# A change to a kernel

A Trainium2 kernel in raw Bass. Each change is traced through the code before it is run; then its result is given, and at the end why.

## The inputs

From the reference program:

~~~python
kernel_name = 'mk_macaron_d2_jaxref_r8_2c658b'
~~~

The reference program's inputs, by name, type and shape:

~~~text
L0_attn_x: float32 [8, 512, 128]
L0_attn_ln_gamma: float32 [128]
L0_attn_ln_beta: float32 [128]
L0_attn_in_proj_w: float32 [128, 512]
L0_attn_conv_w: float32 [256, 4]
L0_attn_conv_b: float32 [256]
L0_attn_x_proj_w: float32 [256, 40]
L0_attn_dt_proj_w: float32 [8, 256]
L0_attn_dt_proj_b: float32 [256]
L0_attn_A_log: float32 [256, 16]
L0_attn_D: float32 [256]
L0_attn_out_proj_w: float32 [256, 128]
L0_attn_glu_w: float32 [128, 256]
L0_attn_glu_b: float32 [256]
L0_ffn_W_gate: float32 [128, 8]
L0_ffn_W1: float32 [8, 128, 512]
L0_ffn_b1: float32 [8, 512]
L0_ffn_W2: float32 [8, 512, 128]
L0_ffn_b2: float32 [8, 128]
L1_attn_Wqkv: float32 [384, 128]
L1_attn_bqkv: float32 [384]
L1_attn_Wout: float32 [128, 128]
L1_attn_bout: float32 [128]
L1_ffn_w1s: float32 [128, 512]
L1_ffn_w2s: float32 [128, 512]
L1_ffn_w3s: float32 [512, 128]
L1_ffn_W1: float32 [8, 128, 512]
L1_ffn_W2: float32 [8, 128, 512]
L1_ffn_W3: float32 [8, 512, 128]
L1_ffn_Wg: float32 [128, 8]
~~~

## The kernel

This version passes the check below. Parts that the changes do not touch are left out, as marked.

~~~python
from contextlib import ExitStack
import numpy as np
import concourse.bass as bass
from concourse import mybir
F32 = mybir.dt.float32
F32R = mybir.dt.float32r
ALU = mybir.AluOpType
ACT = mybir.ActivationFunctionType
AX = mybir.AxisListType
NSEQ, SEQ, D = 8, 512, 128
P = 128
NT = SEQ // P
EPS = 1e-5
E = 8
HID = 512
HC = HID // P
INNER, NST, RANK, TAPS = 256, 16, 8, 4
NH = INNER // P
# ... lines 19 to 50 left out
def ln_tiles(sb, tag=""):
# ... lines 52 to 62 left out
def root(eng, T, eps):
    return eng.activation(T["sd"][:], T["mv"][:, :, 1], ACT.Sqrt, bias=eps[:, 0:1])
def normed(eng, T, dst, src):
    for k in range(NT):
        x = eng.tensor_scalar(dst[:, k, :], src[:, k, :], T["mv"][:, k, 0:1], T["rs"][:, k:k + 1], ALU.subtract, ALU.mult)
    return x
def transposes(eng, out, src, ident):
    for k in range(NT):
        x = eng.transpose(out[:, k * P:(k + 1) * P], src[:, k, :], ident[:])
    return x
def three(eng, out, ahi, alo, bhi, blo):
    eng.matmul(out, ahi, bhi, start=True, stop=False)
    eng.matmul(out, ahi, blo, start=False, stop=False)
    return eng.matmul(out, alo, bhi, start=False, stop=True)
def consts(nc, S, sb):
    C = dict(ident=sb("ident", [P, P]), eps=sb("eps", [P, 1]), one=sb("one", [P, 1]), pow2=sb("pow2", [P, E]))
    zeroed = S.count("ident_zeroed")
    def pool(eng):
        eng.memset(C["ident"][:], 0.0).then_inc(zeroed.sem)
        eng.wait_ge(zeroed.sem, zeroed.at(0))
        eng.affine_select(out=C["ident"][:], in_=C["ident"][:], compare_op=ALU.not_equal, fill=1.0,
                          base=0, pattern=[[-1, P]], channel_multiplier=1)
        eng.memset(C["one"][:], 1.0)
        eng.memset(C["eps"][:], EPS)
        for e in range(E):
            eng.memset(C["pow2"][:, e:e + 1], float(1 << (E - 1 - e)))
    with nc.Block() as block:
        block.gpsimd(pool)
    return C
def ffn0_weights(a):
    return dict(up=lambda e: a["L0_ffn_W1"][e], down=lambda e: a["L0_ffn_W2"][e].rearrange("(c p) d -> p c d", p=P),
                gate=a["L0_ffn_W_gate"], b1=a["L0_ffn_b1"].rearrange("e (c p) -> (e c) p", p=P), b2=a["L0_ffn_b2"])
class Bank:
    def __init__(self, psum):
        self.psum, self.free = psum, None
    def wait(self, eng):
        if self.free is not None:
            eng.wait_ge(*self.free)
class Side:
    def __init__(self, eng, pieces, places, back=-1):
        self.eng, self.pieces, self.places, self.back, self.begun = eng, pieces, places, back, {}
    def step(self, v):
        s, j = divmod(v, E * HC)
        s -= self.back
        if 0 <= s < NSEQ:
            if s not in self.begun:
                self.begun[s] = self.pieces(self.eng, s)
            for _ in range(self.places.count(j)):
                next(self.begun[s], None)
def weave(*parts):
    slot, live = min(first for first, _ in parts), list(parts)
    while live:
        for part in list(live):
            if slot >= part[0] and next(part[1], "end") == "end":
                live.remove(part)
        slot += 1
def ffn0_up(nc, S, sb, w, raw):
    W = dict(up_hi=sb("up_hi", [P, E, HID], F32R), up_lo=sb("up_lo", [P, E, HID], F32R), dn=sb("dn", [P, E, HC, D]), wg=sb("wg", [P, E]),
             b1=sb("b1", [P, E, HC]), b1_rows=sb("b1_rows", [E * HC, P]), b2=sb("b2", [E, D]))
    W["small"] = S.dma("f0_small_loaded", 1, ("wg", "b1", "b2"))
    W["raw_ld"] = [S.dma(f"f0_raw{r}_loaded", 2) for r in range(4)]
    W["dn_ld"] = [S.dma(f"f0_down{e}_loaded") for e in range(E)]
    W["split"] = S.count("f0_weights_split", E, ("hi", "lo"))
    W["b1_T"], W["b1_at"] = S.count("f0_b1_turned"), S.count("f0_b1_ready")
    split, raw_ld = W["split"], W["raw_ld"]
    def sync_small(eng):
        eng.dma_start(W["wg"][:], w["gate"]).then_inc(W["small"].sem, 16)
        eng.dma_start(W["b1_rows"][:], w["b1"]).then_inc(W["small"].sem, 16)
        eng.dma_start(W["b2"][:], w["b2"]).then_inc(W["small"].sem, 16)
    def sync_experts(eng):
        for e in range(E):
            if e >= 4:
                eng.wait_ge(split.sem, split.at(e - 4, "lo"))
            eng.dma_start(raw[e % 4][:], w["up"](e)).then_inc(raw_ld[e % 4].sem, 16)
            eng.dma_start(W["dn"][:, e, :, :], w["down"](e)).then_inc(W["dn_ld"][e].sem, 16)
    def pool(eng):
        for e in range(E):
            eng.wait_ge(raw_ld[e % 4].sem, raw_ld[e % 4].at(e // 4))
            eng.tensor_copy(W["up_hi"][:, e, :], raw[e % 4][:]).then_inc(split.sem)
            eng.wait_ge(split.sem, split.at(e, "hi"))
# ... lines 143 to 149 stand in the diff
    xn, xT = sb("xn" + tag, [P, NT, D]), sb("xT" + tag, [P, SEQ])
    xT_hi = [sb(f"xT_hi{p}" + tag, [P, SEQ], F32R) for p in range(2)]
    xT_lo = [sb(f"xT_lo{p}" + tag, [P, SEQ], F32R) for p in range(2)]
    lg, top = sb("lg" + tag, [P, NT, E]), sb("top" + tag, [P, NT, 8])
    sel, ex, den = sb("sel" + tag, [P, NT, E]), sb("ex" + tag, [P, NT, E]), sb("den" + tag, [P, NT])
    mk = [sb(f"mk{p}" + tag, [P, NT, E]) for p in range(2)]
    mkT = sb("mkT" + tag, [E, SEQ])
    hf = [sb(f"hf{r}" + tag, [P, SEQ]) for r in range(NR)]
    n = "f0" + tag
    pd = S.count(n + "_prep_dve", NSEQ, ("stats", "mv", "rs", "out", "lo", "lg", "top", "sel", "sub", "pick", "sum", "rec", "mk"))
    pa = S.count(n + "_prep_act", NSEQ, ("sd", "xT", "hi", "exp"))
    pp = S.count(n + "_prep_pe", NSEQ, ("T", "gate"))
    up_done, relu, y_done = S.count(n + "_up_done", END), S.count(n + "_relu_done", END), S.count(n + "_down_done", END)
# ... lines 163 to 169 stand in the diff
        XB.wait(eng)
        transposes(eng, XB.psum, xn, C["ident"]).then_inc(pp.sem)
        XB.free = (pd.sem, pd.at(s, "lo"))
        yield
        eng.wait_ge(pa.sem, pa.at(s, "xT"))
        if s == 0:
            eng.wait_ge(W["small"].sem, W["small"].at(0, "b2"))
        XB.wait(eng)
        for k in range(NT):
            x = eng.matmul(XB.psum[:, k * E:(k + 1) * E], xT[:, k * P:(k + 1) * P], W["wg"][:], start=True, stop=True)
        x.then_inc(pp.sem)
        XB.free = (pd.sem, pd.at(s, "lg"))
        yield
    def prep_act(eng, s):
        q = s % 2
        eng.wait_ge(pd.sem, pd.at(s, "mv"))
        root(eng, T, C["eps"]).then_inc(pa.sem)
        yield
        if s >= 1:
            eng.wait_ge(pp.sem, pp.at(s - 1, "gate"))
        eng.wait_ge(pp.sem, pp.at(s, "T"))
        eng.copy(xT[:], XB.psum[:]).then_inc(pa.sem)
        yield
        if s >= 2:
            eng.wait_ge(up_done.sem, up_done.at((s - 1) * NJ - 1))
        eng.copy(xT_hi[q][:], XB.psum[:]).then_inc(pa.sem)
        yield
        eng.wait_ge(pd.sem, pd.at(s, "sub"))
        eng.activation(ex[:], lg[:], ACT.Exp).then_inc(pa.sem)
        yield
    def prep_dve(eng, s):
        q = s % 2
        eng.wait_ge(*x_ready(s))
        bn_stats(eng, T, x_at(s)).then_inc(pd.sem)
        yield
        eng.wait_ge(pd.sem, pd.at(s, "stats"))
        bn_mean(eng, T).then_inc(pd.sem)
        yield
        eng.wait_ge(pa.sem, pa.at(s, "sd"))
        eng.reciprocal(T["rs"][:], T["sd"][:]).then_inc(pd.sem)
        yield
        if s >= 1:
            eng.wait_ge(pp.sem, pp.at(s - 1, "T"))
        eng.wait_ge(pd.sem, pd.at(s, "rs"))
        normed(eng, T, xn, x_at(s)).then_inc(pd.sem)
        yield
        eng.wait_ge(pa.sem, pa.at(s, "hi"))
        eng.tensor_tensor(xT_lo[q][:], XB.psum[:], xT_hi[q][:].bitcast(F32), ALU.subtract).then_inc(pd.sem)
        yield
        eng.wait_ge(pp.sem, pp.at(s, "gate"))
        eng.tensor_copy(lg[:], XB.psum[:, 0:NT * E].rearrange("p (k e) -> p k e", e=E)).then_inc(pd.sem)
        yield
        eng.wait_ge(pd.sem, pd.at(s, "lg"))
        eng.memset(T["tick"][:], 0.0)
        for k in range(NT):
            x = eng.max(top[:, k, :], lg[:, k, :])
        x.then_inc(pd.sem)
        yield
        second, first = top[:, :, 1:2].to_broadcast([P, NT, E]), top[:, :, 0:1].to_broadcast([P, NT, E])
        eng.wait_ge(pd.sem, pd.at(s, "top"))
        eng.tensor_tensor(sel[:], lg[:], second, ALU.is_ge).then_inc(pd.sem)
        yield
        eng.wait_ge(pd.sem, pd.at(s, "sel"))
        eng.tensor_tensor(lg[:], lg[:], first, ALU.subtract).then_inc(pd.sem)
        yield
        eng.wait_ge(pa.sem, pa.at(s, "exp"))
        eng.tensor_tensor(ex[:], ex[:], sel[:], ALU.mult).then_inc(pd.sem)
        yield
        eng.wait_ge(pd.sem, pd.at(s, "pick"))
        eng.reduce_sum(den[:], ex[:], AX.X).then_inc(pd.sem)
        yield
        eng.wait_ge(pd.sem, pd.at(s, "sum"))
        eng.reciprocal(den[:], den[:]).then_inc(pd.sem)
        yield
        eng.wait_ge(pd.sem, pd.at(s, "rec"))
        eng.scalar_tensor_tensor(mk[q][:], ex[:], 0.5 / E, den[:, :, None].to_broadcast([P, NT, E]), ALU.mult, ALU.mult).then_inc(pd.sem)
        yield
    def pe(eng):
        side = Side(eng, prep_pe, PREP_PE)
        for v in SLOTS:
            if 0 <= v < END:
                s, j = divmod(v, NJ)
                e, c = divmod(j, HC)
                H, h, q = HB[hbank(v)], slice(c * P, (c + 1) * P), s % 2
                if j == 0:
                    eng.wait_ge(pd.sem, pd.at(s, "lo"))
                if s == 0 and c == 0:
                    eng.wait_ge(W["split"].sem, W["split"].at(e, "lo"))
                H.wait(eng)
                three(eng, H.psum[:], W["up_hi"][:, e, h], W["up_lo"][:, e, h], xT_hi[q][:], xT_lo[q][:]).then_inc(up_done.sem)
                H.free = (relu.sem, relu.at(v))
            if LEAD <= v < END + LEAD:
                J = v - LEAD
                s, j = divmod(J, NJ)
                e, c = divmod(j, HC)
                Y, r = YB[ybank(J // HC)], J % NR
                if s == 0 and c == 0:
                    eng.wait_ge(W["dn_ld"][e].sem, W["dn_ld"][e].at(0))
                if c == 0:
                    Y.wait(eng)
                eng.wait_ge(relu.sem, relu.at(J))
                for k in range(NT):
                    t = slice(k * P, (k + 1) * P)
                    x = eng.matmul(Y.psum[:, t], hf[r][:, t], W["dn"][:, e, c, :], start=c == 0 and k == 0, stop=c == HC - 1 and k == NT - 1, skip_group_check=True)
                x.then_inc(y_done.sem)
                if c == HC - 1:
                    Y.free = (acc_done.sem, acc_done.at(J // HC))
            s, j = divmod(v, NJ)
            if 0 <= s < NSEQ and j == 2:
                eng.wait_ge(pd.sem, pd.at(s, "mk"))
                XB.wait(eng)
                for k in range(NT):
                    x = eng.transpose(XB.psum[0:E, k * P:(k + 1) * P], mk[s % 2][:, k, :], C["ident"][:])
                x.then_inc(bias_p.sem)
                XB.free = (bias_a.sem, bias_a.at(s))
            if 0 <= s < NSEQ and j == 4:
                XB.wait(eng)
                for k in range(NT):
                    x = eng.matmul(XB.psum[:, k * P:(k + 1) * P], mkT[:, k * P:(k + 1) * P], W["b2"][:], start=True, stop=True)
                x.then_inc(bias_p.sem)
                XB.free = (bias_d.sem, bias_d.at(s))
            side.step(v)
            yield
    def act(eng):
        side = Side(eng, prep_act, PREP_ACT)
        for v in SLOTS:
            s, j = divmod(v, NJ)
            if 0 <= v < END:
                e, c = divmod(j, HC)
                if v == 0:
                    eng.wait_ge(W["b1_at"].sem, W["b1_at"].at(0))
                if v >= NR:
                    eng.wait_ge(y_done.sem, y_done.at(v - NR))
                eng.wait_ge(up_done.sem, up_done.at(v))
                eng.activation(hf[v % NR][:], HB[hbank(v)].psum[:], ACT.Relu, bias=W["b1"][:, e, c:c + 1]).then_inc(relu.sem)
                if j == 3:
                    if s >= 1:
                        eng.wait_ge(bias_p.sem, bias_p.at(s - 1, "mm"))
                    eng.wait_ge(bias_p.sem, bias_p.at(s, "T"))
                    eng.copy(mkT[:], XB.psum[0:E, :]).then_inc(bias_a.sem)
            side.step(v)
            yield
# ... lines 312 to 318 stand in the diff
                q = s % 2
                if c == HC - 1:
                    eng.wait_ge(y_done.sem, y_done.at(J))
                    if e == 0:
                        eng.wait_ge(pd.sem, pd.at(s, "mk"))
                        eng.wait_ge(*acc_ready(s))
                    elif e == 1:
                        eng.wait_ge(bias_d.sem, bias_d.at(s))
                    else:
                        eng.wait_ge(acc_done.sem, acc_done.at(s * E + e - 1))
                    Y = YB[ybank(J // HC)].psum
                    for k in range(NT):
                        x = eng.scalar_tensor_tensor(acc[q][:, k, :], Y[:, k * P:(k + 1) * P], mk[q][:, k, e:e + 1], acc[q][:, k, :], ALU.mult, ALU.add)
                    x.then_inc(acc_done.sem)
                if j == HC:
                    eng.wait_ge(bias_p.sem, bias_p.at(s, "mm"))
                    eng.wait_ge(acc_done.sem, acc_done.at(s * E))
                    eng.tensor_tensor(acc[q][:], acc[q][:], XB.psum[:].rearrange("p (k d) -> p k d", d=D), ALU.add).then_inc(bias_d.sem)
            side.step(v)
            yield
    def x_read(s):
        return pd.sem, pd.at(s, "out")
    def done(s):
        return acc_done.sem, acc_done.at(s * E + E - 1)
    return dict(pe=pe, act=act, dve=dve, x_read=x_read, done=done, slots=SLOTS)
def mamba(S, C, sb, a, x_at, x_ready, o, o_free, rows_dram, da, da_free, PD, PH, XM):
    NJ, RA, RP, RB = NST * NH, 4, 3, 3
    END, LAG = NSEQ * NJ, 2
    XW = RANK + 2 * NST
    def two(name, shape):
        return [sb(name + str(p) + "_m", shape) for p in range(2)]
    T = ln_tiles(sb, "_m")
    w_in, w_x = sb("w_in", [P, 2 * INNER]), sb("w_x", [P, NH, XW])
    w_dt2, w_out = sb("w_dt2", [RANK, INNER]), sb("w_out", [P, NH, D])
    w_glu, b_glu, ones = sb("w_glu", [P, 2 * D]), sb("b_glu", [1, 2 * D]), sb("ones", [1, P], F32R)
    ones_f, b_hi, b_lo = sb("ones_f", [1, P]), sb("b_hi", [1, 2 * D], F32R), sb("b_lo", [1, 2 * D], F32R)
    rows, cols = sb("rows", [8, P]), sb("cols", [P, 8])
    a_neg, conv_w, cv = sb("a_neg", [P, NH, NST]), sb("conv_w", [P, NH, TAPS]), [sb(f"cv{h}", [P, SEQ]) for h in range(NH)]
    tap = sb("tap", [P, SEQ])
    xn, xm, skip = sb("xn_m", [P, NT, D]), sb("xm_m", [P, NT, D]), two("skip", [P, NT, D])
    hT, xi = sb("hT", [P, SEQ]), sb("xi", [P, NH, TAPS - 1 + SEQ])
    u, sz = two("u", [P, NH, SEQ]), two("sz", [P, NH, SEQ])
    xdb = sb("xdb", [XW, SEQ])
    dt, du = two("dt", [P, NH, SEQ]), two("du", [P, NH, SEQ])
    ph = [sb(f"ph{r}", [P, SEQ]) for r in range(RP)]
    bt = [sb(f"bt{r}", [P, SEQ]) for r in range(RB)]
    ct = [sb(f"ct{r}", [P, SEQ]) for r in range(RB)]
    y = two("y", [P, NH, SEQ])
    gT, sg = sb("gT", [P, SEQ]), sb("sg", [P, NT, D])
    GAM, BET, CB, DV, DB = 0, 1, 2, 4, 6
    vec_ld, mat_ld = S.dma("m_vectors_loaded", 5), S.dma("m_weights_loaded", 8)
    zeroed = S.count("m_zeroed", 1, ("ones", "one_r", "xi", "b_hi", "b_lo"))
    rows_T, a_exp = S.count("m_rows_turned"), S.count("m_a_exp")
    ready = S.count("m_consts_ready", 1, ("cols", "a"))
    pd = S.count("m_prep_dve", NSEQ, ("stats", "mv", "rs", "out", "skip", "stats2", "mv2", "rs2", "out2", "h", "sp0", "du0", "sp1", "du1"))
    pa = S.count("m_prep_act", NSEQ, ("sd", "sd2", "e0", "e1", "e2", "e3", "u0", "u1", "x", "v0", "a0", "x0", "v1", "a1", "x1", "l0", "l1"))
    pp = S.count("m_prep_pe", NSEQ, ("T", "in0", "in1", "in2", "in3", "x", "dt0", "dt1"))
    pm = S.count("m_prep_tap", NSEQ, ("m01", "m11", "m02", "m12", "m03", "m13"))
    pc = S.count("m_prep_pool", NSEQ, ("t00", "t10", "t01", "t11", "t02", "t12", "t03", "t13"))
    kept = S.dma("m_rows_kept", NSEQ)
    b_ld, c_ld = [S.dma(f"m_b{r}_spread", END) for r in range(RB)], [S.dma(f"m_c{r}_spread", END) for r in range(RB)]
    da_done, db_done = S.count("m_decay_done", END), S.count("m_db_done", END)
    hs_done, ph_done, ys_done = S.count("m_scan_done", END), S.count("m_ph_done", END), S.count("m_ysum_done", NSEQ * (NJ - NH))
    td = S.count("m_tail_dve", NSEQ, ("yd0", "yd1", "y20", "y21", "go0", "go1", "fin"))
    tp, ta = S.count("m_tail_pe", NSEQ, ("op", "gl0", "gl1")), S.count("m_tail_act", NSEQ, ("gT", "sg0", "sg1"))
    PREP_PE = (14, 16, 17, 18, 19, 25, 27, 28)
    PREP_ACT = (10, 12, 17, 18, 19, 20, 24, 24, 26, 28, 28, 28, 29, 29, 29, 29, 29)
    PREP_DVE = (9, 9, 11, 11, 11, 11, 11, 13, 13, 15, 30, 30, 30, 30)
    PREP_POOL = (19, 19, 20, 20, 21, 21, 22, 22)
    TAIL_PE, TAIL_ACT, TAIL_DVE = (3, 5, 7), (4, 6, 8), (1, 1, 2, 2, 6, 8, 8)
    SLOTS = range(-NJ, END + 10)
    def row(ap):
        return ap.rearrange("(h p) -> h p", p=P)
    def sync_weights(eng):
        eng.dma_start(rows[GAM:GAM + 1, :], row(a["L0_attn_ln_gamma"])).then_inc(vec_ld.sem, 16)
        eng.dma_start(rows[BET:BET + 1, :], row(a["L0_attn_ln_beta"])).then_inc(vec_ld.sem, 16)
        eng.dma_start(rows[CB:CB + 2, :], row(a["L0_attn_conv_b"])).then_inc(vec_ld.sem, 16)
        eng.dma_start(rows[DV:DV + 2, :], row(a["L0_attn_D"])).then_inc(vec_ld.sem, 16)
        eng.dma_start(rows[DB:DB + 2, :], row(a["L0_attn_dt_proj_b"])).then_inc(vec_ld.sem, 16)
        eng.dma_start(w_in[:], a["L0_attn_in_proj_w"]).then_inc(mat_ld.sem, 16)
# ... lines 399 to 407 left out
    def sync(eng):
        for v in SLOTS:
            s, j = divmod(v, NJ)
# ... lines 411 to 414 left out
            if v % NH == 0 and 0 <= N < END // NH:
# ... lines 416 to 421 left out
            if v % NH == 1 and 0 <= N < END // NH:
# ... lines 423 to 426 left out
    def pool(eng):
# ... lines 428 to 436 left out
        for v in SLOTS:
            if 0 <= v - LAG < END and (v - LAG) % NJ >= NH:
# ... lines 439 to 455 left out
    def prep_pe(eng, s):
# ... lines 457 to 459 left out
        transposes(eng, XM.psum, xm, C["ident"]).then_inc(pp.sem)
# ... lines 461 to 481 left out
    def prep_act(eng, s):
        q = s % 2
        eng.wait_ge(pd.sem, pd.at(s, "mv"))
        root(eng, T, C["eps"]).then_inc(pa.sem)
        yield
        eng.wait_ge(pd.sem, pd.at(s, "mv2"))
        root(eng, T, C["eps"]).then_inc(pa.sem)
# ... lines 489 to 514 left out
        for h in range(NH):
            if s >= 2 and h == 0:
                eng.wait_ge(db_done.sem, db_done.at((s - 1) * NJ - 1))
# ... lines 518 to 526 left out
        for h in range(NH):
            eng.wait_ge(pa.sem, pa.at(s, f"x{h}"))
            eng.activation(du[q][:, h, :], du[q][:, h, :], ACT.Ln, bias=C["one"][:, 0:1]).then_inc(pa.sem)
            yield
    def prep_dve(eng, s):
        q = s % 2
        eng.wait_ge(*x_ready(s))
        bn_stats(eng, T, x_at(s)).then_inc(pd.sem)
# ... lines 535 to 542 left out
        normed(eng, T, xn, x_at(s)).then_inc(pd.sem)
        yield
        eng.wait_ge(pd.sem, pd.at(s, "out"))
        eng.tensor_tensor(skip[q][:], x_at(s)[:], xn[:], ALU.add).then_inc(pd.sem)
# ... lines 547 to 592 left out
    G = XM.psum[:].rearrange("p (k c) -> p k c", k=2)
    def tail_act(eng, s):
# ... lines 595 to 599 left out
        for i in range(2):
# ... lines 601 to 603 left out
            eng.activation(sg[:, 2 * i:2 * i + 2, :], G[:, :, D:2 * D], ACT.Sigmoid).then_inc(ta.sem)
            yield
    def tail_dve(eng, s):
        q = s % 2
        for h in range(NH):
            eng.wait_ge(*summed(s * NJ + NJ - NH + h))
# ... lines 610 to 615 left out
        for i in range(2):
# ... lines 617 to 619 left out
            eng.tensor_tensor(o[q][:, 2 * i:2 * i + 2, :], G[:, :, 0:D], sg[:, 2 * i:2 * i + 2, :], ALU.mult).then_inc(td.sem)
# ... lines 621 to 624 left out
    def decay(eng, J):
        s, j = divmod(J, NJ)
# ... lines 627 to 632 left out
        eng.activation(da[J % RA][:], dt[s % 2][:, j % NH, :], ACT.Exp, scale=a_neg[:, j % NH, j // NH:j // NH + 1]).then_inc(da_done.sem)
    def times_b(eng, J):
        s, j = divmod(J, NJ)
        N = J // NH
        if j == 0:
            eng.wait_ge(pd.sem, pd.at(s, "du1"))
        if J >= 1:
            eng.wait_ge(hs_done.sem, hs_done.at(J - 1))
        eng.wait_ge(b_ld[N % RB].sem, b_ld[N % RB].at(N // RB))
        eng.tensor_tensor(PD[:], du[s % 2][:, j % NH, :], bt[N % RB][:], ALU.mult).then_inc(db_done.sem)
    def scan(eng, J):
        eng.wait_ge(da_done.sem, da_done.at(J))
        eng.wait_ge(db_done.sem, db_done.at(J))
        if J >= 1:
            eng.wait_ge(ph_done.sem, ph_done.at(J - 1))
        eng.tensor_tensor_scan(PH[:], da[J % RA][:], PD[:], 0.0, ALU.mult, ALU.add).then_inc(hs_done.sem)
    def times_c(eng, J):
        s, j = divmod(J, NJ)
        N, n, h = J // NH, j // NH, j % NH
        eng.wait_ge(hs_done.sem, hs_done.at(J))
        eng.wait_ge(c_ld[N % RB].sem, c_ld[N % RB].at(N // RB))
        if n == 0:
            if s >= 2 and h == 0:
                eng.wait_ge(tp.sem, tp.at(s - 2, "op"))
            out = y[s % 2][:, h, :]
        else:
            if J >= RP and (J - RP) % NJ >= NH:
                eng.wait_ge(*summed(J - RP))
            out = ph[J % RP][:]
        eng.tensor_tensor(out, PH[:], ct[N % RB][:], ALU.mult).then_inc(ph_done.sem)
    def summed(J):
        s, j = divmod(J, NJ)
        return ys_done.sem, ys_done.at(s * (NJ - NH) + j - NH)
    def ysum(eng, J):
        s, j = divmod(J, NJ)
        eng.wait_ge(ph_done.sem, ph_done.at(J))
        if j >= 2 * NH:
            eng.wait_ge(*summed(J - NH))
        eng.tensor_tensor(y[s % 2][:, j % NH, :], y[s % 2][:, j % NH, :], ph[J % RP][:], ALU.add).then_inc(ys_done.sem)
    def pe(eng):
        side, late = Side(eng, prep_pe, PREP_PE), Side(eng, tail_pe, TAIL_PE, 1)
        for v in SLOTS:
            if v == -NJ:
                eng.wait_ge(vec_ld.sem, vec_ld.at(4))
                eng.transpose(XM.psum[:, 0:8], rows[0:8, :], C["ident"][0:8, 0:8]).then_inc(rows_T.sem)
                XM.free = (ready.sem, ready.at(0, "cols"))
            late.step(v)
            side.step(v)
            yield
    def act(eng):
        side, late = Side(eng, prep_act, PREP_ACT), Side(eng, tail_act, TAIL_ACT, 1)
        for v in SLOTS:
            if v == -NJ:
                eng.wait_ge(mat_ld.sem, mat_ld.at(7))
                eng.activation(a_neg[:], a_neg[:], ACT.Exp).then_inc(a_exp.sem)
            if 0 <= v + 1 < END:
                decay(eng, v + 1)
            late.step(v)
            side.step(v)
            yield
    def dve(eng):
        side, late = Side(eng, prep_dve, PREP_DVE), Side(eng, tail_dve, TAIL_DVE, 1)
        for v in SLOTS:
            if v == -NJ:
                eng.wait_ge(rows_T.sem, rows_T.at(0))
                eng.tensor_copy(cols[:], XM.psum[:, 0:8]).then_inc(ready.sem)
                eng.wait_ge(a_exp.sem, a_exp.at(0))
                eng.tensor_scalar(a_neg[:], a_neg[:], -1.0, None, ALU.mult).then_inc(ready.sem)
            if 0 <= v < END:
                scan(eng, v)
            if 0 <= v + 1 < END:
                times_b(eng, v + 1)
            if 0 <= v < END:
                times_c(eng, v)
            late.step(v)
            side.step(v)
            yield
    def x_read(s):
        return pd.sem, pd.at(s, "skip")
    def done(s):
        return td.sem, td.at(s, "fin")
    return dict(pe=pe, act=act, dve=dve, sync=sync, pool=pool, sync_weights=sync_weights, x_read=x_read, done=done)
def front(nc, S, C, bank, xin, xout, a, f0, xs):
    NJ, LM, LB = E * HC, 56, 110
    END = NSEQ * NJ
    with ExitStack() as ctx:
        def sb(name, shape, dt=F32):
            return ctx.enter_context(nc.sbuf_tensor(name, shape, dt))
        B = [Bank(b) for b in bank]
        HB, YB, PD, PH, XB, XM = B[0:2], B[2:4], bank[4], bank[5], B[6], B[7]
        raw = [sb(f"raw{r}", [P, HID]) for r in range(4)]
        xp, zero = sb("xp", [P, NT, D]), sb("zero", [P, D])
        acc, o = [[sb(f"{n}{p}", [P, NT, D]) for p in range(2)] for n in ("acc", "o")]
        rows_dram = [nc.dram_tensor(f"bc_rows{p}", [2 * NST, SEQ], F32, kind="Internal").ap() for p in range(2)]
        x_ld, acc_ld = S.dma("f0_x_loaded", NSEQ), S.dma("f0_acc_loaded", NSEQ)
        out_st, zeroed, cleared = S.dma("f0_out_stored", NSEQ), S.count("f0_zero_ready"), S.dma("f0_xs_cleared", 4)
        W = ffn0_up(nc, S, sb, f0, raw)
        def first(k, until):
            return k % 2 if until <= LB else 0
        def second(k, since):
            return k % 2 if since >= END + 2 else 1
        A = ffn0(S, C, sb, W, "a", lambda s: xp, lambda s: (x_ld.sem, x_ld.at(s)), acc, lambda s: (acc_ld.sem, acc_ld.at(s)),
                 lambda J: first(J, J + 1), lambda G: first(G, 4 * G + 6), HB, YB, XB)
# ... lines 736 to 742 stand in the diff
            W["sync_experts"](eng)
            M["sync_weights"](eng)
            for v in A["slots"]:
                s, j = divmod(v, NJ)
                if j == 0 and s < NSEQ:
                    if s >= 2:
                        eng.wait_ge(*M["x_read"](s - 2))
                    eng.dma_start(acc[s % 2][:], tokens(xin, s)).then_inc(acc_ld.sem, 16)
                if j == 26 and s + 2 < NSEQ:
                    eng.wait_ge(*A["x_read"](s + 1))
                    eng.dma_start(xp[:], tokens(xin, s + 2)).then_inc(x_ld.sem, 16)
                if j == 8 and s < NSEQ and s % 2 == 0:
                    i = s // 2
                    eng.wait_ge(zeroed.sem, zeroed.at(0))
                    eng.dma_start(xs[i * CLEAR * P:(i + 1) * CLEAR * P, :].rearrange("(k p) d -> p k d", p=P),
                                  zero[:, None, :].to_broadcast([P, CLEAR, D])).then_inc(cleared.sem, 16)
                yield
# ... lines 760 to 766 stand in the diff
        def sync(eng):
            weave((-12, sync_a(eng)), (LM - NJ, M["sync"](eng)), (LB - 12, sync_b(eng)))
            eng.wait_ge(cleared.sem, cleared.at(3))
            eng.wait_ge(out_st.sem, out_st.at(NSEQ - 1))
        def pool(eng):
            W["pool"](eng)
            eng.memset(zero[:], 0.0).then_inc(zeroed.sem)
            M["pool"](eng)
        def act(eng):
            weave((-12, A["act"](eng)), (LM - NJ, M["act"](eng)), (LB - 12, F["act"](eng)))
# ... lines 777 to 783 stand in the diff
            XB.free = (W["b1_at"].sem, W["b1_at"].at(0))
            weave((-12, A["pe"](eng)), (LM - NJ, M["pe"](eng)), (LB - 12, F["pe"](eng)))
        with nc.Block() as block:
            block.sync(sync)
            block.gpsimd(pool)
            block.scalar(act)
            block.vector(dve)
            block.tensor(pe)
def attention(nc, S, C, bank, xin, xout, a):
    NB, KP = SEQ // QB, SEQ + 2 * PAD
    BB = 4
    UB = 2 * BB
    GU = HG * NB // UB
    NU = NSEQ * GU
    VW = HG * HD + 1
    PVW = 96
    scale = float(1.0 / np.sqrt(np.float32(HD)))
    with ExitStack() as ctx:
        def sb(name, shape, dt=F32):
            return ctx.enter_context(nc.sbuf_tensor(name + "_a", shape, dt))
        def two(name, shape):
            return [sb(name + str(p), shape) for p in range(2)]
        T = ln_tiles(sb)
        w_q, w_k = sb("w_q", [P, HG, P]), sb("w_k", [P, HG, P])
        w_v, w_o = sb("w_v", [P, D]), sb("w_o", [P, D])
        b_rows, b_cols = sb("b_rows", [2 * HG, P]), sb("b_cols", [P, 2 * HG])
        b_vo, b_all = sb("b_vo", [1, 2 * D]), sb("b_all", [P, 2, D])
        ones, band = sb("ones", [1, P]), sb("band", [P, KW])
        own, fold = sb("own", [P, HG * HD]), sb("fold", [P, QB])
        xp, xn = sb("xp", [P, NT, D]), sb("xn", [P, NT, D])
        xT = sb("xT", [P, KP])
        qd = [[sb(f"qd{p}{g}", [P, NB, HG, QB]) for g in range(HG)] for p in range(2)]
        kT = [[sb(f"kT{p}{g}", [P, KP]) for g in range(HG)] for p in range(2)]
        vb = two("vb", [KW, NB * HG * VW + PVW - VW])
        vb4 = [v[:, 0:NB * HG * VW].rearrange("p (b g c) -> p b g c", b=NB, g=HG) for v in vb]
        sc = [sb(f"s{r}", [P, UB, KW]) for r in range(4)]
        mx = [sb(f"mx{r}", [P, UB]) for r in range(4)]
        pT, rc = two("pT", [KW, UB, P]), two("rc", [P, UB])
        o1, oT, o = two("o1", [P, UB, HG * HD]), sb("oT", [P, SEQ]), two("o", [P, NT, D])
        BS, BT, BO, BZ, BX = bank[0:2], bank[2:4], bank[4], bank[5], bank[6:8]
        zeroed = S.count("a_zeroed", 1, ("w_q", "w_k", "b_rows", "ones"))
        small, mats = S.dma("a_biases_loaded", 2), S.dma("a_weights_loaded", 6)
        tri = S.count("a_masks", 1, ("band", "own", "fold") + tuple(f"{n}{r}" for n in ("ge", "le", "own", "fold") for r in range(HG)))
        padded, vb_one, qd_zero = S.count("a_pads_zeroed"), S.count("a_values_set", 2), S.count("a_queries_zeroed", 8)
        bias_p, bias_d = S.count("a_bias_pe", 1, ("cols", "all")), S.count("a_bias_dve", 1, ("cols", "all"))
        x_ld, ox_ld, out_st = S.dma("a_x_loaded", NSEQ), S.dma("a_skip_loaded", NSEQ), [S.dma(f"a_out{p}_stored", NSEQ // 2) for p in range(2)]
        ln_d, ln_a = S.count("a_norm_dve", NSEQ, ("stats", "mv", "rs", "out")), S.count("a_norm_act", NSEQ)
        pp = S.count("a_prep_pe", NSEQ, ("T", "m0", "m1", "m2", "m3", "vm0", "vm1", "vm2", "vm3", "m4", "m5", "m6", "m7"))
        pa = S.count("a_prep_act", NSEQ, ("xT", "e0", "e2", "e4", "e6"))
        pd = S.count("a_prep_dve", NSEQ, ("e1", "e3", "v0", "v1", "v2", "v3", "e5", "e7"))
        bz_zero = S.count("a_bz_zeroed")
        sc_done, sm_done, sub_done = S.count("a_scores_done", NU * 2), S.count("a_masked", NU * 2), S.count("a_max_dve", NU, ("max", "sub"))
        exp_done, turned, pT_done = S.count("a_exp_done", NU), S.count("a_p_turned", NU * 2), S.count("a_p_copied", NU * 2)
        pv_done, on_done = S.count("a_pv_done", NU * 2), S.count("a_out_dve", NU, ("rc", "on", "om"))
        ot_done = S.count("a_fold_done", NU)
        oc_done, op_done, r_done, ob_done = S.count("a_oT_copied", NSEQ), S.count("a_proj_done", NSEQ), S.count("a_row_done", NSEQ), S.count("a_bias_added", NSEQ)
        wT = a["L1_attn_Wqkv"]
        def heads(wx):
            return wx[:].rearrange("p g (r c) -> p (g r) c", r=HG)[:, :, 0:HD]
        def sync(eng):
            eng.dma_start(xp[:], tokens(xin, 0)).then_inc(x_ld.sem, 16)
            eng.dma_start(w_v[:], wT[:, 2 * D:3 * D]).then_inc(mats.sem, 16)
            eng.dma_start(w_o[:], a["L1_attn_Wout"]).then_inc(mats.sem, 16)
            eng.dma_start(b_vo[:, 0:D], a["L1_attn_bqkv"][2 * D:3 * D].rearrange("(o n) -> o n", o=1)).then_inc(mats.sem, 16)
            eng.dma_start(b_vo[:, D:2 * D], a["L1_attn_bout"].rearrange("(o n) -> o n", o=1)).then_inc(mats.sem, 16)
            eng.wait_ge(zeroed.sem, zeroed.at(0, "w_k"))
            for k, wx in enumerate((w_q, w_k)):
                eng.dma_start(heads(wx), wT[:, k * D:(k + 1) * D].rearrange("p (h c) -> p h c", c=HD)).then_inc(mats.sem, 16)
            eng.wait_ge(zeroed.sem, zeroed.at(0, "b_rows"))
            for k in range(2):
                eng.dma_start(b_rows[k * HG:(k + 1) * HG, :].rearrange("g (r c) -> g r c", r=HG)[:, :, 0:HD],
                              a["L1_attn_bqkv"][k * D:(k + 1) * D].rearrange("(g r c) -> g r c", g=HG, r=HG)).then_inc(small.sem, 16)
            for s in range(1, 3):
                eng.wait_ge(ln_d.sem, ln_d.at(s - 1, "out"))
                eng.dma_start(xp[:], tokens(xin, s)).then_inc(x_ld.sem, 16)
            for s in range(NSEQ):
                if s >= 1:
                    eng.wait_ge(r_done.sem, r_done.at(s - 1))
                    eng.dma_start(tokens(xout, s), o[(s - 1) % 2][:]).then_inc(out_st[(s - 1) % 2].sem, 16)
                if s >= 2:
# ... lines 864 to 910 left out
        def prep_pe(eng, s, name):
            q, X = s % 2, BANK[name]
            if name == "T":
# ... lines 914 to 918 left out
                transposes(eng, X, xn, C["ident"]).then_inc(pp.sem)
# ... lines 920 to 1037 left out
        def norm_act(eng, s):
            eng.wait_ge(ln_d.sem, ln_d.at(s, "mv"))
            root(eng, T, C["eps"]).then_inc(ln_a.sem)
# ... lines 1041 to 1062 left out
        def less_max(eng, u):
            X, M = sc[u % 4], mx[u % 4]
            eng.wait_ge(sm_done.sem, sm_done.at(2 * u + 1))
            eng.reduce_max(M[:], X[:], AX.X).then_inc(sub_done.sem)
            eng.wait_ge(sub_done.sem, sub_done.at(u, "max"))
            eng.tensor_tensor(X[:], X[:], M[:, :, None].to_broadcast([P, UB, KW]), ALU.subtract).then_inc(sub_done.sem)
# ... lines 1069 to 1071 left out
        def turn(eng, u, c):
# ... lines 1073 to 1076 left out
            for j in range(BB):
                x = eng.transpose(BT[c][0:KW, j * P:(j + 1) * P], sc[u % 4][:, c * BB + j, :], C["ident"][:])
# ... lines 1079 to 1118 left out
        def pe(eng):
            eng.wait_ge(small.sem, small.at(1))
            eng.transpose(BX[0][:, 0:2 * HG], b_rows[:], C["ident"][0:2 * HG, 0:2 * HG]).then_inc(bias_p.sem)
# ... lines 1122 to 1222 left out
def ffn1(nc, S, C, bank, xin, xout, w, xs, ys, tag):
    NU, U, R = 2, 4, 4
    U32, I32 = mybir.dt.uint32, mybir.dt.int32
    with ExitStack() as ctx:
        def sb(name, shape, dt=F32):
            return ctx.enter_context(nc.sbuf_tensor(name + tag, shape, dt))
# ... lines 1229 to 1235 left out
        dn = sb("dn", [P, E + 1, HC, D])
# ... lines 1237 to 1256 left out
        HB, HT, XB, YB = bank[0:4], bank[4:6], bank[6], bank[7]
# ... lines 1258 to 1270 left out
        sup, sgel, shf = S.count("f1_shared_up", NSEQ * HC), S.count("f1_shared_gelu", NSEQ * HC), S.count("f1_shared_hidden", NSEQ * HC)
        sdn, sacc = S.count("f1_shared_down", NSEQ * HC), S.count("f1_shared_acc", NSEQ)
# ... lines 1273 to 1313 left out
        def prep_pe(eng, s):
# ... lines 1315 to 1318 left out
            transposes(eng, HB[q], xn[q], C["ident"]).then_inc(pp[q].sem)
# ... lines 1320 to 1329 left out
        def prep_act(eng, s):
# ... lines 1331 to 1333 left out
            root(eng, T[q], C["eps"]).then_inc(pa[q].sem)
            yield
            eng.wait_ge(pp[q].sem, pp[q].at(i, "T"))
            eng.copy(xT[q][:], HB[q][:]).then_inc(pa[q].sem)
            yield
            eng.copy(xT_hi[:, cols], HB[q][:]).then_inc(pa[q].sem)
# ... lines 1340 to 1346 left out
        def prep_dve(eng, s):
# ... lines 1348 to 1364 left out
            eng.tensor_tensor(xT_lo[:, cols], HB[q][:], xT_hi[:, cols].bitcast(F32), ALU.subtract).then_inc(pd[q].sem)
# ... lines 1366 to 1369 left out
        def pe1(eng):
# ... lines 1371 to 1375 left out
            eng.matmul(XB[:, 0:TILES * E], tri[:], ohr[:], start=True, stop=True).then_inc(ranked.sem)
            eng.matmul(YB[:, 0:TILES * E], one_r[:], ohr[:], start=True, stop=True).then_inc(ranked.sem)
# ... lines 1378 to 1385 left out
        def dve1(eng):
# ... lines 1387 to 1389 left out
            pow2 = C["pow2"][:, None, :].to_broadcast([P, TILES, E])
# ... lines 1391 to 1407 left out
            eng.tensor_copy(tot[:], YB[:, 0:TILES * E].rearrange("p (t e) -> p e t", e=E)).then_inc(rt.sem)
# ... lines 1409 to 1430 left out
            eng.tensor_tensor(wt[:], XB[:, 0:TILES * E].rearrange("p (t e) -> p t e", e=E), exc[:].rearrange("p e t -> p t e"), ALU.add).then_inc(rt.sem)
# ... lines 1432 to 1456 left out
        def pe2(eng):
            for J in range(NSEQ * HC + 2):
                if J < NSEQ * HC:
                    s, c = divmod(J, HC)
# ... lines 1461 to 1463 left out
                    for u in range(NU):
                        x = three(eng, HB[2 * r + u][:], up_hi[u][:, E, h], up_lo[u][:, E, h], xT_hi[:, at], xT_lo[:, at])
                    x.then_inc(sup.sem)
                if J >= 2:
                    s, c = divmod(J - 2, HC)
# ... lines 1469 to 1471 left out
                    for k in range(NT):
                        t = slice(k * P, (k + 1) * P)
                        x = eng.matmul(HT[s % 2][:, t], hf[(J - 2) % 4][:, t], dn[:, E, c, :], start=c == 0 and k == 0, stop=c == HC - 1 and k == NT - 1, skip_group_check=True)
                    x.then_inc(sdn.sem)
        def act2(eng):
            for q in range(2):
                eng.dma_start(xp[q][:], tokens(xin, q)).then_inc(x_ld[q].sem, 16)
            for J in range(NSEQ * HC):
# ... lines 1480 to 1483 left out
                eng.activation(gel[r][:], HB[2 * r][:], ACT.Gelu).then_inc(sgel.sem)
                s = J // HC - 1
                if J % HC == 2 and s >= 0 and s + 2 < NSEQ:
                    eng.wait_ge(sacc.sem, sacc.at(s))
                    eng.dma_start(xp[s % 2][:], tokens(xin, s + 2)).then_inc(x_ld[s % 2].sem, 16)
        def dve2(eng):
            by_slot = te[:].rearrange("o (n u) -> o n u", u=U)
            for J in range(NSEQ * HC + 2):
                if J < NSEQ * HC:
# ... lines 1493 to 1496 left out
                    eng.tensor_tensor(hf[J % 4][:], gel[r][:], HB[2 * r + 1][:], ALU.mult).then_inc(shf.sem)
                if J >= 2 and (J - 2) % HC == HC - 1:
                    s = (J - 2) // HC
# ... lines 1500 to 1523 left out
        def turn_in(eng, h):
# ... lines 1525 to 1527 left out
            eng.transpose(XB[:, 0:P], xg[h % R][:], C["ident"][:]).then_inc(t_T.sem)
        def pe3(eng):
# ... lines 1530 to 1532 left out
            for h in range(RT + 2):
                if h < RT:
# ... lines 1535 to 1541 left out
                    for u in range(NU):
                        hi, lo = (t[u][:, bass.ds(e, 1), :].rearrange("p a n -> p (a n)") for t in (up_hi, up_lo))
                        x = three(eng, HB[2 * r + u][:], x_hi[h % R][:], x_lo[h % R][:], hi, lo)
# ... lines 1545 to 1547 left out
                if 1 <= h <= RT:
# ... lines 1549 to 1552 left out
                    for c in range(HC):
                        x = eng.transpose(HT[r][:, c * P:(c + 1) * P], hf[r][:, c * P:(c + 1) * P], C["ident"][:])
                    x.then_inc(t_ht.sem)
                if h >= 2:
# ... lines 1557 to 1560 left out
                    for c in range(HC):
                        x = eng.matmul(YB[:, 0:D], hT[r][:, c * P:(c + 1) * P], dn[:, bass.ds(e, 1), c, :].rearrange("p a n -> p (a n)"), start=c == 0, stop=c == HC - 1)
                    x.then_inc(t_dn.sem)
        def hi_in(eng, h):
# ... lines 1565 to 1567 left out
            eng.copy(x_hi[h % R][:], XB[:, 0:P]).then_inc(t_hi.sem)
        def act3(eng):
            hi_in(eng, 0)
            hi_in(eng, 1)
            for h in range(RT + 1):
                if h < RT:
# ... lines 1574 to 1577 left out
                    eng.activation(gel[r][:], HB[2 * r][:], ACT.Gelu).then_inc(t_gel.sem)
# ... lines 1579 to 1586 left out
        def lo_in(eng, h):
            eng.wait_ge(t_hi.sem, t_hi.at(h))
            eng.tensor_tensor(x_lo[h % R][:], XB[:, 0:P], x_hi[h % R][:].bitcast(F32), ALU.subtract).then_inc(t_lo.sem)
        def dve3(eng):
            lo_in(eng, 0)
            lo_in(eng, 1)
            for h in range(RT + 2):
                if h < RT:
# ... lines 1595 to 1598 left out
                    eng.tensor_tensor(hf[r][:], gel[r][:], HB[2 * r + 1][:], ALU.mult).then_inc(t_hf.sem)
                if h + 2 < RT:
                    lo_in(eng, h + 2)
                if h >= 2:
# ... lines 1603 to 1606 left out
                    eng.tensor_copy(yb[r], YB[:, 0:D]).then_inc(t_yc.sem)
# ... lines 1608 to 1616 left out
        def dve4(eng):
            for g in range(NSEQ):
                A, Y = acc_all[:, tokens_at(g), :], xn_all[:, tokens_at(g), :]
                eng.wait_ge(gathered[g].sem, gathered[g].at(NT - 1))
                eng.scalar_tensor_tensor(A, Y, 0.5, A, ALU.mult, ALU.add).then_inc(summed.sem)
# ... lines 1622 to 1636 left out
def program(nc, a, out):
    with ExitStack() as ctx:
        S = Signals(nc, ctx)
        C = consts(nc, S, lambda name, shape, dt=F32: ctx.enter_context(nc.sbuf_tensor(name, shape, dt)))
        bank = [ctx.enter_context(nc.psum_tensor(f"bank{b}", [P, SEQ], F32)) for b in range(8)]
# ... lines 1642 to 1646 left out
        front(nc, S, C, bank, x[0], x[1], a, f0, xs)
        ffn1(nc, S, C, bank, x[1], x[2], f1, xs, ys, "_f1")
        attention(nc, S, C, bank, x[2], x5, a)
        ffn1(nc, S, C, bank, x5[SEQ:, :], out, f1, xs, ys, "_f1b")
# ... lines 1651 to 1668 left out
~~~

## The check

Each version is built for the chip and then run in the instruction-level simulator with its race detector on. The run must end, and the outputs must be finite and agree with the reference within bounds. A version can fail by a data race, a semaphore race, a deadlock, NaN or inf, wrong values, a read of memory that it has not written, or a refusal by the build. The simulator fills memory that was never written with NaN and refuses most reads of bytes that still belong to an earlier tile.

## Change 1, to the kernel above

~~~diff
--- before.py
+++ after.py
@@ -143,7 +143,7 @@
             eng.tensor_tensor(W["up_lo"][:, e, :], raw[e % 4][:], W["up_hi"][:, e, :].bitcast(F32), ALU.subtract).then_inc(split.sem)
     W.update(sync_small=sync_small, sync_experts=sync_experts, pool=pool)
     return W
-def ffn0(S, C, sb, W, tag, x_at, x_ready, acc, acc_ready, hbank, ybank, HB, YB, XB):
+def ffn0(S, C, sb, W, tag, x_at, x_ready, acc, acc_ready, hbank, ybank, HB, YB, XB, late=0):
     NJ, NR, LEAD = E * HC, 3, 2
     END = NSEQ * NJ
     T = ln_tiles(sb, tag)
@@ -163,7 +163,7 @@
     acc_done = S.count(n + "_acc_done", NSEQ * E)
     bias_p, bias_a, bias_d = S.count(n + "_bias_pe", NSEQ, ("T", "mm")), S.count(n + "_bias_act", NSEQ), S.count(n + "_bias_dve", NSEQ)
     PREP_PE, PREP_ACT, PREP_DVE = (25, 27), (23, 26, 26, 29), (22, 22, 24, 24, 27, 28, 28, 28, 28, 30, 30, 30, 30)
-    SLOTS = range(-12, END + 6)
+    SLOTS = range(-12, END + 7)
     def prep_pe(eng, s):
         q = s % 2
         eng.wait_ge(pd.sem, pd.at(s, "out"))
@@ -312,7 +312,7 @@
     def dve(eng):
         side = Side(eng, prep_dve, PREP_DVE)
         for v in SLOTS:
-            J = v - LEAD
+            J = v - LEAD - late
             s, j = divmod(J, NJ)
             if 0 <= J < END:
                 e, c = divmod(j, HC)
@@ -736,7 +736,7 @@
         M = mamba(S, C, sb, a, lambda s: acc[s % 2], A["done"], o, lambda s: (out_st.sem, out_st.at(s - 2)), rows_dram,
                   raw, (W["split"].sem, W["split"].at(E - 1, "lo")), PD, PH, XM)
         F = ffn0(S, C, sb, W, "b", lambda s: o[s % 2], M["done"], o, M["done"],
-                 lambda J: second(J, LB + J), lambda G: second(G, LB + 4 * G), HB, YB, XB)
+                 lambda J: second(J, LB + J), lambda G: second(G, LB + 4 * G), HB, YB, XB, late=1)
         def sync_a(eng):
             eng.dma_start(xp[:], tokens(xin, 0)).then_inc(x_ld.sem, 16)
             W["sync_small"](eng)
@@ -760,7 +760,7 @@
         def sync_b(eng):
             for v in F["slots"]:
                 s, j = divmod(v, NJ)
-                if s >= 1 and j == 3:
+                if s >= 1 and j == 4:
                     eng.wait_ge(*F["done"](s - 1))
                     eng.dma_start(tokens(xout, s - 1), o[(s - 1) % 2][:]).then_inc(out_st.sem, 16)
                 yield
@@ -777,7 +777,7 @@
         def dve(eng):
             eng.wait_ge(W["b1_T"].sem, W["b1_T"].at(0))
             eng.tensor_copy(W["b1"][:].rearrange("p e c -> p (e c)"), XB.psum[:, 0:E * HC]).then_inc(W["b1_at"].sem)
-            weave((-12, A["dve"](eng)), (LM - NJ, M["dve"](eng)), (LB - 12, F["dve"](eng)))
+            weave((LB - 12, F["dve"](eng)), (LM - NJ, M["dve"](eng)), (-12, A["dve"](eng)))
         def pe(eng):
             eng.wait_ge(W["small"].sem, W["small"].at(0, "b2"))
             eng.transpose(XB.psum[:, 0:E * HC], W["b1_rows"][:], C["ident"][0:E * HC, 0:E * HC]).then_inc(W["b1_T"].sem)
~~~

### Trace

1. Hunks in order:
 - `ffn0` gains `late=0`.
 - `SLOTS` of both ffn0 instances runs to `END + 6` inclusive (262).
 - `J = v - LEAD - late` in `dve` moves accumulation and the bias add; touches `acc`, `YB`, `XB`, `acc_done`, `bias_d`.
 - F is built with `late=1`; its `acc` is `o`.
 - `sync_b` stores at `j == 4` instead of 3; touches `o` and `out_st`.
 - The DVE weave is reordered from A, M, F to F, M, A.

2. Slot arithmetic. `weave` advances each live part by one `next` per slot, in list order. A starts at slot -12 with v = -12, so its slot equals v. M starts at `LM - NJ` = 56 - 32 = 24 with v = -32, so its slot is v + 56. F starts at 98 with v = -12, so its slot is v + 110. END = 256.

3. Longer `SLOTS`. Does v = 262 issue anything new? 262 = 8*32 + 6. Up needs v < 256, down needs v < 258, the bias parts need s < 8, and `Side.step` gives s = 9. `sync_a` at j = 6 does nothing. F's last accumulation, J = 255, comes at v = 258, inside the range. Closed.

4. F late against `Y.wait`. While F holds only `YB[1]` (`second` gives 1 until 110 + 4G >= 258), PE starts group G at v = 4G + 2 and waits for `acc_done.at(G-1)`. DVE issues that with J = 4G - 1 at v = 4G + 2, the same slot. It needs `y_done.at(4G-1)`, issued by PE at v = 4G + 1. F is first in the DVE slot, so M's and A's DVE work of that slot does not stand before it. No cycle from this pair.

5. `XB` with the late bias add. F's add (J with j = 4) falls at v = 32s + 7, slot residue 21. The next PE user is A's transpose at residue 25, and `XB.free` holds `bias_d`. F's own mm is at residue 18. `elif e == 1` waits for `bias_d.at(s)`, and that accumulation (j = 7) comes three slots later. Closed.

6. Store of `o`. `F["done"](s-1)` has J = 32s - 1, issued by DVE at v = 32s + 2; `sync_b` waits at j = 4. The last store is at v = 260, inside the range. M rewrites the same parity of `o` through `go0`, at M v = 32(s+1) + 6, slot 94 + 32s. The store of s - 2 is placed at slot 82 + 32s. M receives `out_st` as `o_free`, but the lines before the `o[q]` write are left out; the slot distance remains positive. Nothing found.

7. DVE order, F reading M. F's first prep piece for s is at v = 32(s-1) + 22, slot 100 + 32s. M's `fin` comes at tail place 8, slot 96 + 32s. F before M in a slot is harmless here: for s = 0, 96 precedes 100.

8. DVE order, M reading A. M is built with `x_ready` = `A["done"]`, and `prep_dve` begins with `eng.wait_ge(*x_ready(s))` before `bn_stats`. `PREP_DVE` starts with 9, 9 and `back` is -1. For s = 0: v = -23, since divmod(-23, 32) = (-1, 9) and -1 + 1 = 0. The slot is -23 + 56 = 33.
 `done(0)` of A is `acc_done.at(7)`. The eighth increment comes from `x.then_inc(acc_done.sem)` with e = 7, c = 3, so J = 31. A has late = 0, so v = 33 and the slot is 33. Both are in the same slot.

9. Could another position in slot 33 save it? F is not live before slot 98. The new list runs `M["dve"]` before `A["dve"]`. M's iteration issues the wait for the eighth accumulation, then `bn_stats` and `bn_mean`; only afterwards does A's iteration issue the J = 31 accumulation, on the same VectorE queue. The Trainium skill states in its PSUM page that the VectorE queue is strict FIFO, so the later accumulation cannot pass the blocked wait. No other engine increments A's `acc_done`. Seven increments stand from J = 3, 7, ..., 27 (slots 5 to 29); the eighth never comes.

10. Other sequences: middle s = 3 has M's wait in slot 33 + 96 = 129 and A's J = 127 in slot 129. Last s = 7 gives 257 for both. The coincidence holds for every s; in the old order A came first and the wait was already fed.

11. Weighing. The late accumulation, `XB` turns and store show no fault on the printed lines. The reversed weave makes DVE wait, in slot 33, for its own later instruction. This is independent of timing and lies before any slot of F. PE and ACT then stall behind missing DVE results, and no output is completed. The forecast is a hang.

Verdict before the run: it deadlocks (chance of passing: 2 in 100).

### Result

The version deadlocked.

~~~text
DeadlockException: Deadlock detected!
simulate(): machine quiescent with 64 timeline(s) still parked — deadlock:
  core 0 I-128: parked on SemWait { wait: SyncWait { sync_type: semaphore, id: 139, ant_name: Some("m_prep_act"), wait_mode: sem_ge_imm, wait_value: Some(9), wait_reg: None }, receive_overhead_ns: 0 }
  core 0 I-1813: parked on SemWait { wait: SyncWait { sync_type: semaphore, id: 138, ant_name: Some("m_prep_dve"), wait_mode: sem_ge_imm, wait_value: Some(2), wait_reg: None }, receive_overhead_ns: 8 }
  core 0 I-4423: parked on SemWait { wait: SyncWait { sync_type: semaphore, id: 128, ant_name: Some("f0a_acc_done"), wait_mode: sem_ge_imm, wait_value: Some(8), wait_reg: None }, receive_overhead_ns: 7 }
[cut]
~~~

## Trying a fix

Steps 8 and 9 found it: `f0a_acc_done` parked at 8 is `done(0)`, the eighth increment of J = 31. `m_prep_dve` at 2, the `mv` count, is missing behind it. The repair can place A before M; F may stay first.

~~~diff
--- before.py
+++ after.py
@@ -778,5 +778,5 @@
             eng.wait_ge(W["b1_T"].sem, W["b1_T"].at(0))
             eng.tensor_copy(W["b1"][:].rearrange("p e c -> p (e c)"), XB.psum[:, 0:E * HC]).then_inc(W["b1_at"].sem)
-            weave((LB - 12, F["dve"](eng)), (LM - NJ, M["dve"](eng)), (-12, A["dve"](eng)))
+            weave((LB - 12, F["dve"](eng)), (-12, A["dve"](eng)), (LM - NJ, M["dve"](eng)))
         def pe(eng):
             eng.wait_ge(W["small"].sem, W["small"].at(0, "b2"))
~~~

In slot 33 A now issues its accumulation J = 31 before M waits for count 8, and likewise 32 slots later for each sequence. F stays first with `late=1`; its waits look to earlier slots, such as M's `fin` at 96 before 100. The remaining risk is a fault in the late `XB` or `o` traffic that the early deadlock hid, partly on left-out lines. The counts leave room, so passing is likely. Chance of passing: 90 in 100.

The patched version passed the check.

The run confirms that A ahead of M in the DVE weave suffices; the patched version was not run on a chip. It cures the fault and adds no wait. It gives up the reversed order of A and M, while F stays first. The longer `SLOTS`, `late=1` and the later store passed only together, so none is proven alone. The PE and ACT weaves already list A before M.

## Why change 1 failed

The rule is that an increment which a wait needs, when it comes from the waiting engine's own stream, must stand ahead of the wait in that stream, since nothing later in that stream can feed the wait. It comes from the code (one VectorE stream in `weave` order) and from the Trainium skill's PSUM page, which gives VectorE a strict FIFO queue. Before the change, A's place ahead of M alone protected slot 33. A chip would hang too (not run).

The trace in hindsight. The trace's forecast of a hang was right, and steps 8 and 9 decided it. Step 6 rested partly on left-out lines before the write of `o[q]`, and said so. The slot of M's `fin` in step 7 and in the fix follows from the seven names of `td` and the seven places of `TAIL_DVE`; the lines that issue `fin` are left out. The deadlock comes before any F slot, so the first run settled nothing about the late accumulation, the `XB` turns or the store. The patched version keeps those edits and the slot numbers of steps 4 to 7, and it passed, which agrees with those steps for the edits taken together.

To carry over. When interleaved generators for one in-order engine are reordered, compute the slot of each wait on a result that another part produces on that same engine, and the slot of the last increment the wait needs; if they are equal, the list order alone decides whether the wait can be fed.
